# A change to a kernel

A Trainium2 kernel in raw Bass. Each change is traced through the code before it is run; then its result is given, and at the end why.

## The inputs

From the reference program:

~~~python
kernel_name = 'mk_xattn_ffn_d2_seqx_r4_3a98b7'
~~~

The reference program's inputs, by name, type and shape:

~~~text
x: float32 [4, 512, 512]
ctx_2048: float32 [4, 512, 512]
mask_BxS2_bk0: bool [4, 512]
L0_ffn_gate_w: float32 [1408, 512]
L0_ffn_up_w: float32 [1408, 512]
L0_ffn_down_w: float32 [512, 1408]
L0_ffn_gate_s: float32 [1408]
L0_ffn_up_s: float32 [1408]
L0_ffn_down_s: float32 [512]
L1_ffn_w_gate: float32 [2048, 512]
L1_ffn_w_up: float32 [2048, 512]
L1_ffn_w_down: float32 [512, 2048]
~~~

## The kernel

This version passes the check below. Parts that the changes do not touch are left out, as marked.

~~~python
import concourse.bass as bass
from concourse import mybir
from contextlib import ExitStack
T, D, B, S2 = 2048, 512, 4, 512
I0, I1 = 1408, 2048
P = 128
NT = T // P
TPB = NT // B
KD = D // P
C0, C1 = I0 // P, I1 // P
PAIRS = NT // 2
FP8_MAX, ACT_FLOOR, W_FLOOR = 448.0, 1e-4, 1e-6
Q_EPS, LN_EPS = 1e-5, 1e-5
HALF_OFFSET = 1536.0
ROUND_HALF = 2.0 ** 23 + 0x6600
ROUND_WHOLE = 2.0 ** 23 + 0x6600
# ... lines 17 to 22 left out
def fused_blocks(nc, x, ctx_t, ctx_n, mask, gate_t, up_t, down_t, gate_s, up_s, down_s,
                 wg_t, wu_t, wd_t, had512, had128, eye, half, out):
    fp32, bf16, fp16 = mybir.dt.float32, mybir.dt.bfloat16, mybir.dt.float16
# ... lines 26 to 28 left out
    AX = mybir.AxisListType
    RMAX, RADD = bass.bass_isa.ReduceOp.max, bass.bass_isa.ReduceOp.add
    with ExitStack() as ctx:
        def sb(name, shape, dt=fp32):
            return ctx.enter_context(nc.sbuf_tensor(name, shape, dt))
        def sem(name):
            return ctx.enter_context(nc.semaphore(name))
        X = sb("X", [P, NT, D])
        H512 = sb("H512", [P, KD, D], fp16)
# ... lines 38 to 47 stand in the diff
        ds_bc = sb("ds_bc", [P, D])
        one_bf = sb("one_bf", [1, P], bf16)
        ones = sb("ones", [16, P])
        one_f = ones[0:1, :]
        mbias = sb("mbias", [1, B * S2], bf16)
        vrow = sb("vrow", [1, B])
        valid = sb("valid", [P, B])
# ... lines 55 to 60 left out
        cmx = sb("cmx", [P, B, 16])
        cmx_top = sb("cmx_top", [16, B])
        cmx_diag = sb("cmx_diag", [16, B, 16])
        cinv = sb("cinv", [P, B, 16])
        csd = sb("csd", [P, B, 16])
        KB = 256
        arena = sb("arena", [P, 161 * KB])
        def cut(kb, words, dt=fp32):
            a = arena[:, int(kb * KB):int(kb * KB) + words]
            return a if dt == fp32 else a.bitcast(dt)
# ... lines 71 to 75 left out
        ctxT = cut(96, 4096).rearrange("p (e k m) -> p e k m", e=2, k=KD)
        wdq = cut(112, 4096).rearrange("p (e k m) -> p e k m", e=2, k=KD)
        a_xn = [cut(128 + 2 * u, 512) for u in range(2)]
        a_v = [cut(132 + 2 * u, 512) for u in range(2)]
        a_pow = cut(136, 512)
# ... lines 81 to 86 stand in the diff
        hh = cut(34, 2816, fp16).rearrange("p (c m) -> p c m", c=C0)
# ... lines 88 to 94 stand in the diff
        b_mark = [cut(16 + 4 * u, 1024, bf16) for u in range(2)]
        w1raw = [cut(24, 2048), cut(84, 2048)]
        Wg = cut(34, 4096, bf16).rearrange("p (k i) -> p k i", k=KD)
# ... lines 98 to 100 left out
        ctxs = cut(96, 16384).rearrange("p (e t k m) -> p e t k m", e=B, t=2, k=KD)
# ... lines 102 to 125 left out
        a_sm = sb("a_sm", [P, 2, 3, KD])
# ... lines 127 to 129 left out
        ps = ctx.enter_context(nc.psum_tensor("ps", [P, 8, 512], fp32))
        def bank(i):
            return ps[:, i, :]
        def bank4(i):
            return ps[:, i, :].rearrange("p (k m) -> p k m", k=4)
# ... lines 135 to 144 left out
        prep, ones_r, mask_r, wdq_r, eye16 = (
            sem(n) for n in ("prep", "ones_ready", "mask_ready", "wdq_ready", "eye16"))
        ds_ps, ds_r, valid_ps, valid_r = sem("ds_ps"), sem("ds_ready"), sem("valid_ps"), sem("valid_ready")
        c_amax0, c_amax, c_turned, c_top, c_all, c_small, c_scaled, c_grid = (
            sem("c_" + n) for n in ("amax0", "amax", "max_turned", "max_top", "all", "small", "scaled", "grid"))
        st_step, st_rstd = {}, {}
        for g in "abcd":
            st_step[g], st_rstd[g] = sem(g + "_stat"), sem(g + "_rstd")
        a_xn_r, a_smalls, a_v_r, a_round, a_xdq_r, a_tp, a_xT_r, a_mm, a_add = (
            sem("a_" + n) for n in ("xn_ready", "smalls", "v_ready", "rounding", "xdq_ready", "transposed", "xT_ready", "product", "added"))
        b_xn_r, b_tp, b_xh_r, b_xl_r, b_gu, b_sil_r, b_h_r, b_hh_r, b_hl_r, b_dn, b_scaled, b_add = (
            sem("b_" + n) for n in ("xn_ready", "transposed", "xh_ready", "xl_ready", "gate_up", "silu", "hidden", "hid_hi", "hid_lo", "down", "scaled", "added"))
        ctx2_in = sem("ctx2_in")
        c_xn_r, c_tp, c_xT_r, c_sc, c_neg, c_p_r, c_ptp, c_pT_r, c_ro, c_norm, c_add = (
            sem("c_" + n) for n in ("xn_ready", "transposed", "xT_ready", "scores", "neg_max", "probs", "probs_transposed", "pT_ready", "readout", "norm", "added"))
        d_xn_r, d_tp, d_xh_r, d_xl_r, d_f, d_fsm, d_fr, d_qtp, d_qT_r, d_gu, d_sil_r, d_h_r = (
            sem("d_" + n) for n in ("xn_ready", "transposed", "xh_ready", "xl_ready", "fwht", "front_smalls", "front_rounded", "q_transposed", "qT_ready", "gate_up", "silu", "hidden"))
        d_bf0, d_bfp, d_bfl = sem("d_butterfly_first"), sem("d_butterfly_pool"), sem("d_butterfly_last_tile")
        d_hl_r = sem("d_hT_low")
# ... lines 164 to 169 stand in the diff
        def tile_of(t, j):
            return t[:, bass.ds(j, 1), :].rearrange("p a d -> p (a d)")
        def wait(eng, s, v):
            if not isinstance(v, int) or v > 0:
                eng.wait_ge(s, v)
        def tiles(eng, body, lead, lag, start=None, stop=None):
# ... lines 176 to 181 left out
                    body(2 * pair + u, u)
            for k in range(end, NT + lag if stop is None else stop):
# ... lines 184 to 189 stand in the diff
            return t[:, e, :].unsqueeze(2).to_broadcast([P, 16, P])
        def at(k, n):
# ... lines 192 to 213 left out
            return w1_src[2][:, 4 * (n - 8):4 * (n - 8) + 4, :]
        @block.sync
# ... lines 216 to 222 stand in the diff
            sp.dma_start(X[:, 0, :], x_v[:, 0, :]).then_inc(x0_in[0], 16)
            for dst, src in ((mhalf[:, :], half), (I32[:, :], eye)):
                sp.dma_start(dst, src).then_inc(const_in, 16)
            sp.dma_start(X[:, 1, :], x_v[:, 1, :]).then_inc(x0_in[1], 16)
            sp.dma_start(ctxT[:, 0, 3, :], ctx_t[0][3 * P:4 * P, :]).then_inc(cT0_in[3], 16)
            sp.dma_start(X[:, 2:4, :], x_v[:, 2:4, :]).then_inc(x_in[0], 16)
# ... lines 229 to 233 left out
            sp.dma_start(H512[:, :, :], had512.rearrange("(k p) m -> p k m", p=P)).then_inc(had_in, 16)
            x_load(2)
            x_load(3)
            def w1a_load(k):
                if k >= 2:
                    sp.wait_ge(w1a_done, 3 * (k - 1))
# ... lines 240 to 251 stand in the diff
            for e in range(B):
                if e:
                    sp.wait_ge(ctx2_in, 32 * e)
                for t, src in enumerate((ctx_t, ctx_n)):
                    sp.dma_start(ctxs[:, B - 1 - e, t, :, :], src[e].rearrange("(k p) m -> p k m", p=P)).then_inc(ctx2_in, 16)
            sp.wait_ge(w1a_done, 3 * NT)
            sp.wait_ge(b_add, NT)
# ... lines 259 to 328 left out
        def _(act):
# ... lines 330 to 337 left out
            def context_back(e, b):
                act.wait_ge(c_round, rounds_by(e, b))
                for n in range(4):
                    last = nc.scalar.activation(wdq[:, e % 2, b, n * P:n * P + P], wdq[:, e % 2, b, n * P:n * P + P], ACT.Copy,
                                                scale=csd[:, e, 4 * b + n:4 * b + n + 1])
                last.then_inc(wdq_r, 1)
            def a_scale(j):
                u = j % 2
                act.wait_ge(a_smalls, 3 * j + 3)
                wait(act, a_round, 4 * j - 4)
                for b in range(KD):
                    nc.scalar.activation(a_v[u][:, b * P:b * P + P], a_xn[u][:, b * P:b * P + P], ACT.Copy,
                                         scale=a_sm[:, u, 2, b:b + 1]).then_inc(a_v_r, 1)
            def a_back(j):
                u = j % 2
                act.wait_ge(a_round, 4 * j + 4)
                wait(act, a_tp, j - 1)
                for b in range(KD):
                    nc.scalar.activation(a_xdq[u][:, b * P:b * P + P], a_q[u][:, b * P:b * P + P], ACT.Copy,
                                         scale=a_sm[:, u, 1, b:b + 1]).then_inc(a_xdq_r, 1)
            def a_evac(j):
# ... lines 359 to 367 stand in the diff
                                         accum_out=wabs[:, i, k:k + 1]).then_inc(w1a_done, 1)
            def b_evac(j):
                at = j % 4 * P
                act.wait_ge(b_tp, j + 1)
                wait(act, b_gu, C0 * (j // 2 - 1))
                nc.scalar.activation(xhT[:, :, at:at + P], bank4(2 + j % 2), ACT.Copy).then_inc(b_xh_r, 1)
            def b_silu(g, c):
                n = C0 * g + c
                act.wait_ge(b_gu, n + 1)
                wait(act, b_h_r, n - 1)
                nc.scalar.activation(b_sil[n % 2], bank(n % 2)[:, 0:2 * P], ACT.Silu, scale=gs[:, c:c + 1]).then_inc(b_sil_r, 1)
            def b_high(g, c):
                n, at = C0 * g + c, g % 2 * 2 * P
                act.wait_ge(b_h_r, n + 1)
                if c == 0:
# ... lines 383 to 434 stand in the diff
            a_scale(0)
            context_scaled(0, 1)
            context_scaled(0, 2)
            context_scaled(0, 3)
            a_scale(1)
            context_back(0, 0)
# ... lines 441 to 588 left out
        def _(dve):
# ... lines 590 to 600 left out
            def norm(g, j, u, dst, ready):
                r = room[g]
                dve.wait_ge(st_rstd[g], j + 1)
                V.tensor_scalar(dst, tile_of(X, j), mv[r][:, u, 0:1], rstd[r][:, u, :], ALU.subtract, ALU.mult).then_inc(ready, 1)
            def first_context_max(b):
                dve.wait_ge(cT0_in[b], 16)
                V.tensor_reduce(cmx[:, 0, 4 * b:4 * b + 4], ctxT[:, 0, b, :].rearrange("p (n m) -> p n m", m=P), AX.X, ALU.max,
                                apply_absolute_value=True).then_inc(c_amax0, 1)
            def context_max(e):
                dve.wait_ge(cT_in[e], 16)
# ... lines 611 to 622 stand in the diff
                w, grid = wdq[:, e % 2, b, :], ctxT[:, e % 2, b, :]
                dve.wait_ge(c_scaled, 4 * e + b + 1)
                V.tensor_scalar(grid.bitcast(i32), w.bitcast(i32), EXPONENT, None, ALU.bitwise_and).then_inc(c_grid, 1)
                dve.wait_ge(c_grid, 8 * e + 2 * b + 1)
                V.tensor_scalar(grid, grid, E4M3_LEAST, ROUND_E4M3, ALU.max, ALU.mult).then_inc(c_grid, 1)
            def context_rounding(e, b):
                w, grid = wdq[:, e % 2, b, :], ctxT[:, e % 2, b, :]
                dve.wait_ge(c_grid, 8 * e + 2 * b + 2)
                V.tensor_tensor(w, w, grid, ALU.add).then_inc(c_round, 1)
                dve.wait_ge(c_round, rounds_by(e, b) - 1)
                V.tensor_tensor(w, w, grid, ALU.subtract).then_inc(c_round, 1)
            def a_stats(j):
                if j < 2:
                    dve.wait_ge(x0_in[j], 16)
                else:
                    dve.wait_ge(x_in[j // 4], 16)
                stats("a", j, j % 2)
            def a_norm(j):
                u = j % 2
# ... lines 642 to 648 stand in the diff
                                apply_absolute_value=True).then_inc(a_smalls, 1)
                dve.wait_ge(a_smalls, n + 1)
                V.tensor_scalar(back, a, ACT_FLOOR, 1.0 / FP8_MAX, ALU.max, ALU.mult).then_inc(a_smalls, 1)
                dve.wait_ge(a_smalls, n + 2)
                V.reciprocal(to8, back).then_inc(a_smalls, 1)
            def a_grids(j):
                u, n = j % 2, 4 * j
                dve.wait_ge(a_v_r, 4 * j + 4)
                wait(dve, a_round, n)
                V.tensor_scalar(a_pow.bitcast(i32), a_v[u].bitcast(i32), EXPONENT, None, ALU.bitwise_and).then_inc(a_round, 1)
                dve.wait_ge(a_round, n + 1)
                V.tensor_scalar(a_grid, a_pow, E4M3_LEAST, ROUND_E4M3, ALU.max, ALU.mult).then_inc(a_round, 1)
            def a_rounding(j):
                u, n = j % 2, 4 * j
                dve.wait_ge(a_round, n + 2)
# ... lines 664 to 683 stand in the diff
            for b in range(KD):
                first_context_max(b)
            a_stats(1)
            context_top(0)
            a_norm(0)
            context_scales(0)
# ... lines 690 to 703 left out
            V.tensor_copy(I16[:, :], I32[:, :]).then_inc(eye16, 1)
            a_stats(2)
            a_residual(0)
            b_stats(0)
            a_norm(2)
# ... lines 709 to 717 stand in the diff
                V.tensor_scalar(mbias[:, :], mrow[:, :], 1.0, -MASKED, ALU.subtract, ALU.mult).then_inc(mask_r, 1)
            def weight_scales():
                dve.wait_ge(w1a_done, 3 * NT)
                V.tensor_reduce(wsum[:, :], wabs[:, :, :], AX.X, ALU.add).then_inc(prep, 1)
                dve.wait_ge(prep, 2)
                V.tensor_scalar(wscale[:, :], wtot[:, :], 1.0 / (D * I1), Q_EPS, ALU.mult, ALU.max).then_inc(prep, 1)
# ... lines 724 to 726 left out
            def b_hidden(g, c):
                n = C0 * g + c
                dve.wait_ge(b_sil_r, n + 1)
                wait(dve, b_hl_r, n - 1)
                V.scalar_tensor_tensor(b_h[n % 2], bank(n % 2)[:, 2 * P:4 * P], us[:, c:c + 1], b_sil[n % 2],
                                       ALU.mult, ALU.mult).then_inc(b_h_r, 1)
            def h_low(g, c):
                n, at = C0 * g + c, g % 2 * 2 * P
                dve.wait_ge(b_hh_r, n + 1)
                if c == 0:
                    wait(dve, b_dn, 2 * g - 2)
                V.tensor_tensor(hl[:, c, at:at + 2 * P], b_h[n % 2], hh[:, c, at:at + 2 * P], ALU.subtract).then_inc(b_hl_r, 1)
            def round_weights(n, u, i):
# ... lines 740 to 743 left out
                V.scalar_tensor_tensor(W1[:, bass.ds(n, 1), :].rearrange("p a w -> p (a w)"), w1raw[u], thr[:, bass.ds(i, 1)],
                                       b_mark[u], ALU.is_gt, ALU.subtract).then_inc(w1_done, 1)
            def b_down(j):
                t = j % 4
                dve.wait_ge(b_dn, j + 1)
                wait(dve, b_add, j - 1)
                V.tensor_tensor(b_tmp[t % 2], bank(6 + t % 2), ds_bc[:, :], ALU.mult).then_inc(b_scaled, 1)
# ... lines 751 to 832 stand in the diff
            def c_body(k, u):
                w = 1 - u
# ... lines 835 to 1025 left out
        def _(pe):
            M = nc.tensor.matmul
            def transposes(dst, src, eye_sb, done):
                for b in range(KD):
                    last = nc.tensor.transpose(dst[:, b, :], src[:, b * P:b * P + P], eye_sb)
                last.then_inc(done, 1)
            def a_turn(j):
# ... lines 1033 to 1062 stand in the diff
            def gate_up_b(g, c):
                n, at = C0 * g + c, g % 2 * 2 * P
                wait(pe, b_h_r, n - 1)
                for i, W in enumerate((gW, uW)):
                    order = [(part, b) for b in range(KD) for part in (xhT, xlT)]
                    if n == 0:
                        order = [(part, b) for part in (xhT, xlT) for b in range(KD)]
                    for part, b in order:
                        if n == 0 and i == 0 and b == 0:
                            pe.wait_ge(b_xh_r if part is xhT else b_xl_r, 2)
                        last = M(bank(n % 2)[:, 2 * P * i:2 * P * i + 2 * P], W[:, b, c * P:c * P + P], part[:, b, at:at + 2 * P],
                                 start=(b == 0 and part is xhT), stop=(b == KD - 1 and part is xlT))
                last.then_inc(b_gu, 1)
# ... lines 1076 to 1081 stand in the diff
                    for part in (hh, hl):
                        last = M(bank(6 + j % 2), part[:, c, at:at + P], dW[:, c, :],
# ... lines 1084 to 1123 stand in the diff
                w = 1 - u
                if on(k + 1):
                    pe.wait_ge(c_xn_r, k + 2)
                    wait(pe, c_xT_r, k)
                    transposes(bank4(w), c_xn[w], I32[:, :], c_tp)
# ... lines 1129 to 1177 left out
            def q_turn(j):
                pe.wait_ge(d_fr, j + 1)
                for b in range(KD):
                    last = nc.tensor.transpose(qT_bank[:, b, :], drh[:, b, :, 0], I16[:, :])
                last.then_inc(d_qtp, 1)
            def gate_up(k, u, n):
# ... lines 1184 to 1186 left out
                for i, W in enumerate((Wg, Wu)):
                    for b in range(KD):
                        last = M(bank(2 * (n % 2) + i), d_qT[u][:, b, :], W[:, b, D * n:D * n + D],
                                 start=(b == 0), stop=(b == KD - 1))
                last.then_inc(d_gu, 1)
            pe.wait_ge(const_in, 32)
            max_turn(0)
            pe.wait_ge(ones_r, 2)
            max_spread(0)
# ... lines 1196 to 1204 stand in the diff
            b_turn(1)
            pe.wait_ge(gu_in, 32)
            for g in range(PAIRS):
                b_group(g)
            pe.wait_ge(b_scaled, NT)
            pe.wait_ge(valid_r, 1)
# ... lines 1211 to 1345 left out
~~~

## The check

Each version is built for the chip and then run in the instruction-level simulator with its race detector on. The run must end, and the outputs must be finite and agree with the reference within bounds. A version can fail by a data race, a semaphore race, a deadlock, NaN or inf, wrong values, a read of memory that it has not written, or a refusal by the build. The simulator fills memory that was never written with NaN and refuses most reads of bytes that still belong to an earlier tile.

## Change 1, to the kernel above

~~~diff
--- before.py
+++ after.py
@@ -38,10 +38,11 @@
         I32 = sb("I32", [P, P])
         I16 = sb("I16", [P, P], fp16)
         mhalf = sb("mhalf", [P, 1])
-        bn, mv, carrier, ve, rstd = {}, {}, {}, {}, {}
+        bn, mv, carrier, ve, rstd, shift = {}, {}, {}, {}, {}, {}
         for r in ("a", "b"):
             bn[r], mv[r], carrier[r] = sb("bn_" + r, [P, 2, 6]), sb("mv_" + r, [P, 2, 2]), sb("carrier_" + r, [P, 2])
             ve[r], rstd[r] = sb("ve_" + r, [P, 2, 1]), sb("rstd_" + r, [P, 2, 1])
+            shift[r] = sb("shift_" + r, [P, 2, 1])
         room = {"a": "a", "b": "b", "c": "a", "d": "b"}
         gs = sb("gs", [P, C0])
         us = sb("us", [P, C0])
@@ -81,6 +82,8 @@
         a_grid = cut(138, 512)
         a_t = cut(140, 512)
         a_q = [cut(142 + 2 * u, 512) for u in range(2)]
+        a_qh = [cut(142 + 2 * u, 256, fp16) for u in range(2)]
+        a_xqT = [cut(150 + 2 * u, 256, fp16).rearrange("p (k m) -> p k m", k=KD) for u in range(2)]
         a_xdq = [cut(146 + 2 * u, 512) for u in range(2)]
         a_xT = [cut(150 + 2 * u, 512).rearrange("p (k m) -> p k m", k=KD) for u in range(2)]
         w1a = [cut(84 + 6 * u, 1536).rearrange("p (w m) -> p w m", w=3) for u in range(2)]
@@ -88,7 +91,8 @@
         hl = cut(45, 2816, fp16).rearrange("p (c m) -> p c m", c=C0)
         xhT = cut(56, 1024, fp16).rearrange("p (k m) -> p k m", k=KD)
         xlT = cut(60, 1024, fp16).rearrange("p (k m) -> p k m", k=KD)
-        b_xn = [cut(64 + 2 * t, 512) for t in range(4)]
+        b_xn = [cut(64 + 2 * u, 512) for u in range(2)]
+        b_xh, b_xl = ([cut(kb + u, 256, fp16) for u in range(2)] for kb in (68, 70))
         b_sil = [cut(72 + 2 * u, 256) for u in range(2)]
         b_h = [cut(76 + 2 * u, 256) for u in range(2)]
         b_tmp = [cut(80 + 2 * u, 512) for u in range(2)]
@@ -164,6 +168,10 @@
         d_htp, d_hT_r, d_y, d_Y_r, d_ysm, d_yr, d_yqtp, d_yqT_r, d_dn, d_add = (
             sem("d_" + n) for n in ("h_transposed", "hT_ready", "y_product", "odd_chunks_ready", "y_smalls", "y_rounded", "yq_transposed", "yqT_ready", "down", "added"))
         d_yq_r, d_yT = sem("d_yq_ready"), [sem("d_yT_first_half"), sem("d_yT_second_half")]
+        a_shift, b_shift = sem("a_shift"), sem("b_shift")
+        a_qT, b_hT = ([sem(f"{n}_turned{u}") for u in range(2)] for n in ("a_queue", "b_queue"))
+        a_part = sem("a_part_added")
+        c_hi_r, c_lo_r = sem("c_high"), sem("c_low")
         out_done = sem("out_done")
         x_v = x.rearrange("(t p) d -> p t d", p=P)
         out_v = out.rearrange("(t p) d -> p t d", p=P)
@@ -184,6 +192,8 @@
                 body(k, k % 2)
         def rounds_by(e, b):
             return 8 * e + 2 * b + 2
+        def context_part(e, b, low):
+            return ctxT[:, e % 2, b, :].bitcast(fp16)[:, D * low:D * low + D]
         def blocks(t, e):
             return t[:, e, :, :].rearrange("p k (n m) -> p (k n) m", m=P)
         def spread(t, e):
@@ -216,7 +226,7 @@
         def _(sp):
             def ctx_load(e):
                 if e >= 2:
-                    sp.wait_ge(wdq_r, KD * (e - 1))
+                    sp.wait_ge(a_mm, TPB * (e - 1))
                 sp.dma_start(ctxT[:, e % 2, :, :], ctx_t[e].rearrange("(k p) m -> p k m", p=P)).then_inc(cT_in[e], 16)
             def x_load(e):
                 sp.dma_start(X[:, TPB * e:TPB * e + TPB, :], x_v[:, TPB * e:TPB * e + TPB, :]).then_inc(x_in[e], 16)
@@ -240,12 +250,37 @@
                 for i in range(2):
                     sp.dma_start(w1a[k % 2][:, i, :], w1_src[i][:, k // 4, D * (k % 4):D * (k % 4) + D]).then_inc(w1a_in[k % 2], 16)
                 sp.dma_start(w1a[k % 2][:, 2, :], w1_src[2][:, k, :]).then_inc(w1a_in[k % 2], 16)
-            for k in range(NT):
-                if k == 2:
-                    ctx_load(2)
-                elif k == 5:
-                    ctx_load(3)
+            def a_turn(j):
+                u = j % 2
+                sp.wait_ge(a_round, 4 * j + 4)
+                sp.wait_ge(a_mm, j - 1)
+                sp.dma_start_transpose(a_xqT[u], a_qh[u]).then_inc(a_qT[u], 16)
+            def b_turn(j):
+                u, at = j % 2, j % 4 * P
+                sp.wait_ge(b_xh_r, j + 1)
+                wait(sp, b_gu, C0 * (j // 2 - 1))
+                sp.dma_start_transpose(xhT[:, :, at:at + P], b_xh[u]).then_inc(b_hT[u], 16)
+                sp.wait_ge(b_xl_r, j + 1)
+                sp.dma_start_transpose(xlT[:, :, at:at + P], b_xl[u]).then_inc(b_hT[u], 16)
+            def b_group(g):
+                n0, n1 = 2 * g + 2, 2 * g + 3
+                sums = (0, 0, 3, 5, 8, 10, 13, 16, 16)
+                a_turn(n0)
+                if sums[g] + 0 < sums[g + 1] and sums[g] + 0 + 2 < NT:
+                    w1a_load(sums[g] + 2)
+                a_turn(n1)
+                if sums[g] + 1 < sums[g + 1] and sums[g] + 1 + 2 < NT:
+                    w1a_load(sums[g] + 3)
+                b_turn(n0)
+                if sums[g] + 2 < sums[g + 1] and sums[g] + 2 + 2 < NT:
+                    w1a_load(sums[g] + 4)
+                b_turn(n1)
+                if g in (0, 2):
+                    ctx_load(2 + g // 2)
+            for k in range(2):
                 w1a_load(k)
+            for g in range(PAIRS - 1):
+                b_group(g)
             sp.wait_ge(mask_r, 2)
             sp.wait_ge(ds_ps, 1)
             sp.wait_ge(a_add, NT)
@@ -359,9 +394,24 @@
                 act.wait_ge(a_tp, j + 1)
                 wait(act, a_mm, j - 1)
                 nc.scalar.activation(a_xT[j % 2], bank4(4), ACT.Copy).then_inc(a_xT_r, 1)
+            def a_normal(j):
+                act.wait_ge(a_shift, j - 1)
+                wait(act, a_v_r, 4 * j - 4)
+                nc.scalar.activation(a_xn[j % 2], tile_of(X, j), ACT.Identity, bias=shift["a"][:, j % 2, :],
+                                     scale=rstd["a"][:, j % 2, :]).then_inc(a_xn_r, 1)
+            def b_normal(j):
+                u = j % 2
+                act.wait_ge(b_shift, j - 1)
+                act.wait_ge(b_xl_r, j - 1)
+                nc.scalar.activation(b_xn[u], tile_of(X, j), ACT.Identity, bias=shift["b"][:, u, :],
+                                     scale=rstd["b"][:, u, :]).then_inc(b_xn_r, 1)
+                act.wait_ge(b_xn_r, j + 1)
+                wait(act, b_hT[u], 32 * (j // 2 - 1))
+                nc.scalar.activation(b_xh[u], b_xn[u], ACT.Copy).then_inc(b_xh_r, 1)
+            def context_high(e, b):
+                act.wait_ge(wdq_r, KD * e + b + 1)
+                nc.scalar.activation(context_part(e, b, 0), wdq[:, e % 2, b, :], ACT.Copy).then_inc(c_hi_r, 1)
             def weight_sums(k):
-                if k >= NT:
-                    return
                 act.wait_ge(w1a_in[k % 2], 48 * (k // 2) + 48)
                 for i in range(3):
                     nc.scalar.activation(w1a[k % 2][:, i, :], w1a[k % 2][:, i, :], ACT.Abs,
@@ -383,52 +433,92 @@
                     wait(act, b_dn, 2 * g - 2)
                 nc.scalar.activation(hh[:, c, at:at + 2 * P], b_h[n % 2], ACT.Copy).then_inc(b_hh_r, 1)
             def b_group(g):
-                n0, n1, more = 2 * g + 2, 2 * g + 3, g + 1 < PAIRS
-                odd, e, following = g % 2 == 1, (g + 2) // 2, (g + 3) // 2
-                sums = (0, 0, 3, 5, 8, 10, 13, 16)
-                for c in range(C0):
-                    b_silu(g, c)
-                    if c >= 1:
-                        b_high(g, c - 1)
-                    if more:
-                        if c == 2:
-                            a_back(n0)
-                        if c == 4:
-                            a_evac(n0)
-                            a_scale(n1)
-                        if c == 7:
-                            a_back(n1)
-                        if c == 9:
-                            a_evac(n1)
-                        if g == 0 and c in (3, 5, 6, 9):
-                            context_scaled(1, (3, 5, 6, 9).index(c))
-                        if g == 1 and c in (3, 5):
-                            context_back(1, 2 + c // 5)
-                        if g in (3, 5) and c == 0:
-                            context_back(e, 3)
-                        if c in (0, 6, 9):
-                            k = sums[g] + (0, 6, 9).index(c)
-                            if k < sums[g + 1]:
-                                weight_sums(k)
-                    elif c == 6:
-                        act.wait_ge(valid_ps, 1)
-                        nc.scalar.activation(valid[:, :], bank(2)[:, 0:B], ACT.Copy).then_inc(valid_r, 1)
-                b_high(g, C0 - 1)
-                if more:
-                    if odd and following < B:
-                        for b in range(KD):
-                            context_scaled(following, b)
-                    elif g in (2, 4):
-                        for b in range(3):
-                            context_back(e, b)
-                    elif g == 0:
-                        context_back(1, 0)
-                    if n0 + 2 < NT:
-                        a_scale(n0 + 2)
-                    b_evac(n0)
-                    b_evac(n1)
-                    if g == 0:
-                        context_back(1, 1)
+                more, odd, e, following, n0, n1 = g + 1 < PAIRS, g % 2 == 1, (g + 2) // 2, (g + 3) // 2, 2 * g + 2, 2 * g + 3
+                sums = (0, 0, 3, 5, 8, 10, 13, 16, 16)
+                b_silu(g, 0)
+                if g in (3, 5):
+                    context_back(e, 3)
+                    context_high(e, 3)
+                if g == 0:
+                    context_high(0, 0)
+                b_silu(g, 1)
+                b_high(g, 0)
+                if g == 1:
+                    context_back(1, 2)
+                    context_high(1, 2)
+                if g == 0:
+                    context_high(0, 1)
+                b_silu(g, 2)
+                b_high(g, 1)
+                if g == 0:
+                    context_high(0, 2)
+                b_silu(g, 3)
+                b_high(g, 2)
+                if g == 1:
+                    context_back(1, 3)
+                    context_high(1, 3)
+                if g == 0:
+                    context_high(0, 3)
+                if more:
+                    a_normal(n1)
+                if g == 0:
+                    context_scaled(1, 0)
+                b_silu(g, 4)
+                b_high(g, 3)
+                if sums[g] < sums[g + 1]:
+                    weight_sums(sums[g])
+                b_silu(g, 5)
+                b_high(g, 4)
+                if more:
+                    a_scale(n1)
+                if g == 0:
+                    context_scaled(1, 1)
+                b_silu(g, 6)
+                b_high(g, 5)
+                if g == 0:
+                    context_scaled(1, 2)
+                if not more:
+                    act.wait_ge(valid_ps, 1)
+                    nc.scalar.activation(valid[:, :], bank(6)[:, 0:B], ACT.Copy).then_inc(valid_r, 1)
+                b_silu(g, 7)
+                b_high(g, 6)
+                if sums[g] + 1 < sums[g + 1]:
+                    weight_sums(sums[g] + 1)
+                b_silu(g, 8)
+                b_high(g, 7)
+                if g == 0:
+                    context_scaled(1, 3)
+                b_silu(g, 9)
+                b_high(g, 8)
+                if more:
+                    b_normal(n0)
+                b_silu(g, 10)
+                b_high(g, 9)
+                if sums[g] + 2 < sums[g + 1]:
+                    weight_sums(sums[g] + 2)
+                b_high(g, 10)
+                if more:
+                    b_normal(n1)
+                if n0 + 2 < NT:
+                    a_normal(n0 + 2)
+                    a_scale(n0 + 2)
+                if g == 0:
+                    context_back(1, 0)
+                    context_high(1, 0)
+                    context_back(1, 1)
+                    context_high(1, 1)
+                if not odd and e < B and g:
+                    context_back(e, 0)
+                    context_high(e, 0)
+                    context_back(e, 1)
+                    context_high(e, 1)
+                    context_back(e, 2)
+                    context_high(e, 2)
+                if odd and following < B:
+                    context_scaled(following, 0)
+                    context_scaled(following, 1)
+                    context_scaled(following, 2)
+                    context_scaled(following, 3)
             for b in range(KD - 1):
                 act.dma_start(ctxT[:, 0, b, :], ctx_t[0][b * P:b * P + P, :]).then_inc(cT0_in[b], 16)
             context_scaled(0, 0)
@@ -611,12 +701,12 @@
                 V.tensor_reduce(cmx[:, e, :], blocks(ctxT, e % 2), AX.X, ALU.max, apply_absolute_value=True).then_inc(c_amax, 1)
             def context_top(e):
                 dve.wait_ge(c_turned, e + 1)
-                V.tensor_reduce(cmx_top[:, e:e + 1], ps[0:16, 2, 0:P], AX.X, ALU.max).then_inc(c_top, 1)
+                V.tensor_reduce(cmx_top[:, e:e + 1], ps[0:16, 6, 0:P], AX.X, ALU.max).then_inc(c_top, 1)
                 dve.wait_ge(c_top, 2 * e + 1)
                 V.tensor_scalar(cmx_diag[:, e, :], I32[0:16, 0:16], cmx_top[:, e:e + 1], None, ALU.mult).then_inc(c_top, 1)
             def context_scales(e):
                 dve.wait_ge(c_all, e + 1)
-                V.tensor_scalar(csd[:, e, :], ps[:, 2, 256:272], W_FLOOR, 1.0 / FP8_MAX, ALU.max, ALU.mult).then_inc(c_small, 1)
+                V.tensor_scalar(csd[:, e, :], ps[:, 6, 256:272], W_FLOOR, 1.0 / FP8_MAX, ALU.max, ALU.mult).then_inc(c_small, 1)
                 dve.wait_ge(c_small, 2 * e + 1)
                 V.reciprocal(cinv[:, e, :], csd[:, e, :]).then_inc(c_small, 1)
             def context_grid(e, b):
@@ -642,7 +732,9 @@
                 wait(dve, a_v_r, 4 * j - 4)
                 wait(dve, a_xdq_r, 4 * j - 4)
                 norm("a", j, u, a_xn[u], a_xn_r)
-                n = 3 * j
+                a_smalls_of(j)
+            def a_smalls_of(j):
+                u, n = j % 2, 3 * j
                 a, back, to8 = (a_sm[:, u, i, :] for i in range(3))
                 dve.wait_ge(a_xn_r, j + 1)
                 V.tensor_reduce(a, a_xn[u].rearrange("p (b m) -> p b m", m=P), AX.X, ALU.max,
@@ -664,20 +756,41 @@
                 V.tensor_tensor(a_t, a_v[u], a_grid, ALU.add).then_inc(a_round, 1)
                 dve.wait_ge(a_round, n + 3)
                 wait(dve, a_xdq_r, 4 * j - 4)
-                V.tensor_tensor(a_q[u], a_t, a_grid, ALU.subtract).then_inc(a_round, 1)
+                if j >= 4:
+                    dve.wait_ge(a_qT[u], 16 * (j // 2 - 1))
+                V.tensor_tensor(a_q[u] if j < 2 else a_qh[u], a_t, a_grid, ALU.subtract).then_inc(a_round, 1)
             def a_residual(j):
                 dve.wait_ge(a_mm, j + 1)
                 V.tensor_tensor(tile_of(X, j), tile_of(X, j), bank(5), ALU.add).then_inc(a_add, 1)
+            def a_parts(j, half):
+                u = j % 2
+                for b in (2 * half, 2 * half + 1):
+                    if b == 0:
+                        dve.wait_ge(a_mm, j + 1)
+                    else:
+                        dve.wait_ge(a_part, 3 * (j - 2) + b)
+                    V.scalar_tensor_tensor(tile_of(X, j), bank(2 + b), a_sm[:, u, 1, b:b + 1], tile_of(X, j),
+                                           ALU.mult, ALU.add).then_inc(a_add if b == KD - 1 else a_part, 1)
+            def center(g, j, done):
+                r, u = room[g], j % 2
+                dve.wait_ge(st_rstd[g], j + 1)
+                V.scalar_tensor_tensor(shift[r][:, u, :], mv[r][:, u, 0:1], -1.0, rstd[r][:, u, :],
+                                       ALU.mult, ALU.mult).then_inc(done, 1)
             def b_stats(j):
                 dve.wait_ge(a_add, j + 1)
                 stats("b", j, j % 2)
             def b_norm(j):
                 wait(dve, b_tp, j - 3)
-                norm("b", j, j % 2, b_xn[j % 4], b_xn_r)
+                norm("b", j, j % 2, b_xn[j % 2], b_xn_r)
+            def first_low(j):
+                dve.wait_ge(b_xh_r, j + 1)
+                V.tensor_tensor(xlT[:, :, j * P:j * P + P], bank4(2 + j), xhT[:, :, j * P:j * P + P], ALU.subtract).then_inc(b_xl_r, 1)
             def b_low(j):
-                at = j % 4 * P
                 dve.wait_ge(b_xh_r, j + 1)
-                V.tensor_tensor(xlT[:, :, at:at + P], bank4(2 + j % 2), xhT[:, :, at:at + P], ALU.subtract).then_inc(b_xl_r, 1)
+                V.tensor_tensor(b_xl[j % 2], b_xn[j % 2], b_xh[j % 2], ALU.subtract).then_inc(b_xl_r, 1)
+            def context_low(e, b):
+                dve.wait_ge(c_hi_r, KD * e + b + 1)
+                V.tensor_tensor(context_part(e, b, 1), wdq[:, e % 2, b, :], context_part(e, b, 0), ALU.subtract).then_inc(c_lo_r, 1)
             V.memset(ones[:, :], 1.0).then_inc(ones_r, 1)
             V.memset(one_bf[:, :], 1.0).then_inc(ones_r, 1)
             a_stats(0)
@@ -709,9 +822,9 @@
             b_norm(0)
             a_residual(1)
             b_stats(1)
-            b_low(0)
+            first_low(0)
             b_norm(1)
-            b_low(1)
+            first_low(1)
             def mask_rows():
                 dve.wait_ge(row_in, 64)
                 V.tensor_reduce(vrow[:, :], mrow[:, :].rearrange("p (e m) -> p e m", e=B), AX.X, ALU.max).then_inc(mask_r, 1)
@@ -751,82 +864,127 @@
                 dve.wait_ge(b_scaled, j + 1)
                 V.tensor_tensor(tile_of(X, j), tile_of(X, j), b_tmp[t % 2], ALU.add).then_inc(b_add, 1)
             def b_group(g):
-                n0, n1, more = 2 * g + 2, 2 * g + 3, g + 1 < PAIRS
-                odd, e, following = g % 2 == 1, (g + 2) // 2, (g + 3) // 2
-                for c in range(C0):
-                    if c == 0 and g:
-                        b_down(2 * g - 1)
-                    b_hidden(g, c)
-                    if c >= 1:
-                        h_low(g, c - 1)
-                    if more:
-                        if c == 0:
-                            a_grids(n0)
-                        if c == 1:
-                            a_rounding(n0)
-                        if c == 2:
-                            a_stats(n1)
-                        if c == 3:
-                            a_norm(n1)
-                        if c == 5:
-                            a_grids(n1)
-                        if c == 6:
-                            a_rounding(n1)
-                        if c == 7:
-                            a_residual(n0)
-                            b_stats(n0)
-                        if c == 9:
-                            b_norm(n0)
-                        if g == 0:
-                            if c == 0:
-                                context_top(1)
-                            if c == 2:
-                                context_scales(1)
-                            if c == 4:
-                                context_grid(1, 0)
-                            if c == 8:
-                                context_rounding(1, 0)
-                            if c == 10:
-                                context_grid(1, 1)
-                        elif g == 1 and c in (2, 4):
-                            context_rounding(1, 1 + c // 2)
-                        elif not odd and e < B:
-                            if c in (4, 6, 8):
-                                context_grid(e, c // 2 - 2)
-                                context_rounding(e, c // 2 - 2)
-                        if odd and following < B:
-                            if c == 6:
-                                context_max(following)
-                            if c == 9:
-                                context_top(following)
-                        if g == 6 and c == 6:
-                            mask_rows()
-                    elif c == 2:
-                        weight_scales()
-                h_low(g, C0 - 1)
+                more, odd, e, following, n0, n1 = g + 1 < PAIRS, g % 2 == 1, (g + 2) // 2, (g + 3) // 2, 2 * g + 2, 2 * g + 3
+                if more:
+                    a_grids(n0)
+                    a_rounding(n0)
+                if g:
+                    b_down(2 * g - 1)
+                b_hidden(g, 0)
+                if g == 0:
+                    context_top(1)
+                if g in (3, 5):
+                    context_low(e, 3)
+                if g == 1:
+                    context_rounding(1, 2)
+                    context_rounding(1, 3)
+                if g == 0:
+                    context_low(0, 0)
+                    context_grid(1, 0)
+                    context_grid(1, 1)
+                b_hidden(g, 1)
+                h_low(g, 0)
+                if g == 0:
+                    context_low(0, 1)
+                    context_low(0, 2)
+                if more:
+                    a_stats(n1)
+                if g == 1:
+                    context_low(1, 2)
+                b_hidden(g, 2)
+                h_low(g, 1)
+                if g == 0:
+                    context_scales(1)
+                    context_low(0, 3)
+                if more:
+                    center("a", n1, a_shift)
+                if g == 1:
+                    context_low(1, 3)
+                if not more:
+                    weight_scales()
+                b_hidden(g, 3)
+                h_low(g, 2)
+                if more:
+                    a_smalls_of(n1)
+                if not odd and e < B and g:
+                    context_grid(e, 0)
+                    context_rounding(e, 0)
+                b_hidden(g, 4)
+                h_low(g, 3)
+                if g == 0:
+                    context_grid(1, 2)
+                b_hidden(g, 5)
+                h_low(g, 4)
+                if more:
+                    a_grids(n1)
+                if not odd and e < B and g:
+                    context_grid(e, 1)
+                    context_rounding(e, 1)
+                if more:
+                    a_parts(n0, 0)
+                b_hidden(g, 6)
+                h_low(g, 5)
+                if more:
+                    a_parts(n0, 1)
+                    a_rounding(n1)
+                if g == 6:
+                    mask_rows()
+                b_hidden(g, 7)
+                h_low(g, 6)
+                if more:
+                    b_stats(n0)
+                if odd and following < B:
+                    context_max(following)
+                if g == 0:
+                    context_rounding(1, 0)
+                b_hidden(g, 8)
+                h_low(g, 7)
+                if more:
+                    center("b", n0, b_shift)
+                if odd and following < B:
+                    context_top(following)
+                if not odd and e < B and g:
+                    context_grid(e, 2)
+                    context_rounding(e, 2)
+                b_hidden(g, 9)
+                h_low(g, 8)
+                if more:
+                    a_parts(n1, 0)
+                    b_low(n0)
+                b_hidden(g, 10)
+                h_low(g, 9)
+                if more:
+                    a_parts(n1, 1)
+                h_low(g, 10)
                 if odd and following < B:
                     context_scales(following)
                 if more:
-                    a_residual(n1)
                     b_stats(n1)
-                    if n0 + 2 < NT:
-                        a_stats(n0 + 2)
-                    b_norm(n1)
-                    if n0 + 2 < NT:
-                        a_norm(n0 + 2)
-                    if g == 0:
-                        context_rounding(1, 1)
-                        dve.wait_ge(ds_r, 1)
-                    elif not odd and e < B:
-                        context_grid(e, 3)
-                    b_low(n0)
+                if n0 + 2 < NT:
+                    a_stats(n0 + 2)
+                if more:
+                    center("b", n1, b_shift)
+                if n0 + 2 < NT:
+                    center("a", n0 + 2, a_shift)
+                if more:
                     b_low(n1)
+                if n0 + 2 < NT:
+                    a_smalls_of(n0 + 2)
+                if g == 0:
+                    context_rounding(1, 1)
+                    context_grid(1, 3)
+                    context_low(1, 0)
+                    context_low(1, 1)
+                if not odd and e < B and g:
+                    context_grid(e, 3)
+                    context_rounding(e, 3)
+                    context_low(e, 0)
+                    context_low(e, 1)
+                    context_low(e, 2)
+                if g == 0:
+                    dve.wait_ge(ds_r, 1)
+                if more:
                     b_down(2 * g)
-                    if g == 0:
-                        context_grid(1, 2)
-                        context_grid(1, 3)
-                    elif not odd and e < B:
-                        context_rounding(e, 3)
             context_max(1)
             for g in range(PAIRS):
                 b_group(g)
@@ -1033,30 +1191,41 @@
                 pe.wait_ge(a_xdq_r, 4 * j + 4)
                 wait(pe, a_xT_r, j)
                 transposes(bank4(4), a_xdq[j % 2], I32[:, :], a_tp)
-            def a_product(j):
-                e, u = j // 4, j % 2
+            def first_product(j):
                 pe.wait_ge(a_xT_r, j + 1)
                 wait(pe, a_add, j)
                 for b in range(KD):
-                    if e == 0 or j % 4 == 0:
-                        pe.wait_ge(wdq_r, KD * e + b + 1)
-                    last = M(bank(5), a_xT[u][:, b, :], wdq[:, e % 2, b, :], start=(b == 0), stop=(b == KD - 1))
+                    if j == 0:
+                        pe.wait_ge(wdq_r, b + 1)
+                    last = M(bank(5), a_xT[j][:, b, :], wdq[:, 0, b, :], start=(b == 0), stop=(b == KD - 1))
+                last.then_inc(a_mm, 1)
+            def a_product(j):
+                e, u = j // 4, j % 2
+                pe.wait_ge(a_qT[u], 16 * (j // 2))
+                pe.wait_ge(a_add, j)
+                for b in range(KD):
+                    if j == 2 or j % 4 == 0:
+                        pe.wait_ge(c_lo_r, KD * e + b + 1)
+                    for low in range(2):
+                        last = M(bank(2 + b), a_xqT[u][:, b, :], context_part(e, b, low), start=(low == 0), stop=(low == 1))
                 last.then_inc(a_mm, 1)
             def max_turn(e):
                 if e == 0:
                     pe.wait_ge(c_amax0, KD)
                 else:
                     pe.wait_ge(c_amax, e)
-                nc.tensor.transpose(ps[0:16, 2, 0:P], cmx[:, e, :], I32[:, :]).then_inc(c_turned, 1)
+                if e >= 2:
+                    pe.wait_ge(b_scaled, 4 * e - 7)
+                nc.tensor.transpose(ps[0:16, 6, 0:P], cmx[:, e, :], I32[:, :]).then_inc(c_turned, 1)
             def max_spread(e):
                 pe.wait_ge(c_top, 2 * e + 2)
-                M(ps[:, 2, 256:272], ones[:, :], cmx_diag[:, e, :], start=True, stop=True).then_inc(c_all, 1)
+                M(ps[:, 6, 256:272], ones[:, :], cmx_diag[:, e, :], start=True, stop=True).then_inc(c_all, 1)
             def b_turn(j):
                 pe.wait_ge(b_xn_r, j + 1)
                 wait(pe, b_xl_r, j - 1)
-                if j % 2 == 0:
-                    pe.wait_ge(c_small, 2 * (1 if j == 2 else min((j + 4) // 4, B - 1) if j else 0) + 2)
-                transposes(bank4(2 + j % 2), b_xn[j % 4], I32[:, :], b_tp)
+                if j == 0:
+                    pe.wait_ge(c_small, 2)
+                transposes(bank4(2 + j % 2), b_xn[j % 2], I32[:, :], b_tp)
             def fill_wait(spare, n):
                 for _ in range(n):
                     M(bank(spare)[:, 0:P], I32[:, :], I32[:, :], start=True, stop=True)
@@ -1076,6 +1245,8 @@
             def b_down(j):
                 g, at = j // 2, j % 4 * P
                 wait(pe, b_scaled, j - 1)
+                if j == 0 or j % 4 == 2 and (j + 6) // 4 < B:
+                    pe.wait_ge(c_small, 2 * max((j + 6) // 4, 1) + 2)
                 for c in range(C0):
                     if j % 2 == 0:
                         pe.wait_ge(b_hl_r, C0 * g + c + 1)
@@ -1084,40 +1255,41 @@
                                  start=(c == 0 and part is hh), stop=(c == C0 - 1 and part is hl))
                 last.then_inc(b_dn, 1)
             def b_group(g):
-                n0, n1, more = 2 * g + 2, 2 * g + 3, g + 1 < PAIRS
-                odd, following = g % 2 == 1, (g + 3) // 2
+                more, odd, following, n0, n1 = g + 1 < PAIRS, g % 2 == 1, (g + 3) // 2, 2 * g + 2, 2 * g + 3
                 if g:
-                    pe.wait_ge(b_xl_r, 2 * g + 2)
-                for c in range(C0):
-                    gate_up_b(g, c)
-                    if more:
-                        if c == 4:
-                            a_turn(n0)
-                        if c == 6:
-                            a_product(n0)
-                        if g == 0 and c == 2:
-                            max_spread(1)
-                        if c == 9:
-                            a_turn(n1)
-                        if c == 10:
-                            a_product(n1)
-                        if g == 0 and c == 0:
-                            max_turn(1)
-                        if odd and following < B and c == 8:
-                            max_turn(following)
-                        if odd and following < B and c == 10:
-                            max_spread(following)
-                    elif c == 4:
-                        pe.wait_ge(mask_r, 2)
-                        M(bank(2)[:, 0:B], one_f, vrow[:, :], start=True, stop=True).then_inc(valid_ps, 1)
+                    for u in range(2):
+                        pe.wait_ge(b_hT[u], 32 * g)
+                gate_up_b(g, 0)
+                if g == 0:
+                    max_turn(1)
+                gate_up_b(g, 1)
+                gate_up_b(g, 2)
+                if g == 0:
+                    max_spread(1)
+                gate_up_b(g, 3)
+                gate_up_b(g, 4)
+                if not more:
+                    pe.wait_ge(mask_r, 2)
+                    M(bank(6)[:, 0:B], one_f, vrow[:, :], start=True, stop=True).then_inc(valid_ps, 1)
+                if more:
+                    a_product(n0)
+                gate_up_b(g, 5)
+                gate_up_b(g, 6)
+                gate_up_b(g, 7)
+                gate_up_b(g, 8)
+                if odd and following < B:
+                    max_turn(following)
+                if more:
+                    a_product(n1)
+                gate_up_b(g, 9)
+                gate_up_b(g, 10)
+                if odd and following < B:
+                    max_spread(following)
                 if g == 0:
                     pe.wait_ge(dn_in, 16)
                     pe.wait_ge(ds_r, 1)
                 b_down(2 * g)
-                if more:
-                    b_turn(n0)
-                    b_turn(n1)
-                else:
+                if not more:
                     c_body(-1, 1)
                 b_down(2 * g + 1)
             def c_body(k, u):
@@ -1196,9 +1368,9 @@
             pe.wait_ge(row_in, 64)
             M(bank(7), one_f, ds_row[:, :], start=True, stop=True).then_inc(ds_ps, 1)
             a_turn(0)
-            a_product(0)
+            first_product(0)
             a_turn(1)
-            a_product(1)
+            first_product(1)
             pe.wait_ge(eye16, 1)
             b_turn(0)
             fill_wait(0, 12)
~~~

### Trace

1. The hunks in diff order.
- Buffers: a `shift` dict with two `[P, 2, 1]` tiles. Arena cuts `a_qh` (142, 144 KiB), `a_xqT` (150, 152), `b_xn` cut from four to two (64, 66), `b_xh` (68, 69), `b_xl` (70, 71).
- Semaphores: `a_shift`, `b_shift`, `a_qT[2]`, `b_hT[2]`, `a_part`, `c_hi_r`, `c_lo_r`.
- `context_part` views `ctxT` as fp16 halves.
- SP: `ctx_load` waits on `a_mm`. DMA transposes `a_turn` and `b_turn` are added, and the `w1a` loads are interleaved with them.
- ACT: `a_normal`, `b_normal` and `context_high` are new, and `b_group` is rewritten.
- DVE: context maxima move from bank 2 to bank 6. `a_smalls_of`, `a_parts`, `center`, `first_low` and `context_low` are new. `a_rounding` writes `a_qh` for j ≥ 2, and `b_group` is rewritten.
- PE: `first_product`, and `a_product` into banks 2 to 5. Maxima and the valid row go to bank 6, `b_down` waits on `c_small`, and `b_group` is rewritten.

2. Arena aliasing. `a_xqT[u]` lies over `a_xT[u]`. Is an old reader still live? SP has `sp.wait_ge(a_mm, j - 1)`: for j = 2 that is 1, so `first_product(0)` is done; for j = 3 it is 2. `a_qh[u]` lies over `a_q[u]`, and the write for j = 2 waits on `a_xdq_r` ≥ 4, so `a_back(0)` has finished. `b_xn` ends at KiB 68, `b_xh` fills 68 and 69, `b_xl` fills 70 and 71, and `b_sil` starts at 72. No overlap.

3. The `ctxT` halves. `context_high(0, b)` writes over the grid. It waits on `wdq_r` ≥ b + 1, which follows `context_back`, which waited on `c_round` ≥ 2b + 2, so both reads of the grid are over. `ctx_load(2)` overwrites slot 0 after `a_mm` ≥ 4, meaning products 0 to 3 are done; product 2 itself waited on `c_lo_r` up to 4. Closed.

4. Banks 2 to 5. `a_product(2)` writes bank 2, last used by `b_turn(0)` and read by `b_evac(0)` and `first_low(0)`. `c_lo_r` ≥ 1 comes from a DVE instruction queued after both `first_low` calls, which themselves waited on `b_xh_r`. The Trainium skill's PSUM page gives the VectorE queue as strict FIFO. Banks 4 and 5 are covered by the PE's earlier waits on `a_xT_r` and by `a_add` ≥ 2. For later products, `pe.wait_ge(a_add, j)` covers all four banks, since `a_add` is raised by block 3, which is chained through `a_part`: for j = 2 the waits are 1, 2, 3, and for j = 3 they are 4, 5, 6. Closed.

5. Bank 6. `max_turn(1)` follows the `c_small` ≥ 2 wait of `b_turn(0)`. `b_down(0)` waits on `c_small` ≥ 4, `b_down(2)` on 6 and `b_down(6)` on 8. `max_turn(2)` needs `b_scaled` ≥ 1 and `max_turn(3)` needs 5, which are tiles 0 and 4. The valid row in group 7 follows `gate_up_b(7, 4)`, n = 81, whose `b_h_r` ≥ 80 follows DVE `b_down(12)`. `b_down(14)` starts after a `b_h_r` ≥ 86 wait, and that hidden needed a silu issued after the ACT copy of `valid`. These orders hold.

6. Transposes. All come from SP and are 2-byte with 128 partitions, so they form one stream; the Trainium skill's DMA page warns of two transposing streams. `a_product(2)` waits on `a_qT[0]` ≥ 16, and product 4 on 32. `b_hT[u]` gets two increments of 16 per tile, so group 1's wait of 32 on each means both parts of tiles 2 and 3 have landed.

7. Counts of the new shift semaphores. Who raises them? Only `center(g, j, done)`, one step per call. For "b", group 0 calls `center("b", n0, b_shift)` with n0 = 2, giving 1, then n1 = 3, giving 2. `b_normal(j)` waits on `b_shift` ≥ j − 1: 1 for j = 2 and 2 for j = 3. This matches.

8. For "a", the DVE still normalizes tile 2 itself: the preamble prints `a_norm(2)`, and no `center` for tile 2 is added there. The first call is `center("a", n1, a_shift)` in group 0, with n1 = 3, giving 1. The next is `center("a", n0 + 2, a_shift)` at the end of group 0, tile 4, giving 2. So tile j's shift is ready at count j − 2.

9. Does `a_normal` wait on that count? It has `act.wait_ge(a_shift, j - 1)`. For j = 3 that is 2, one more than tile 3's own step. Can the second step arrive while ACT waits? ACT calls `a_normal(3)` in group 0 after `b_silu(0, 3)` and `b_high(0, 2)`, ahead of `b_silu(0, 4)`.

10. DVE in group 0: `center("a", 3)` after `h_low(0, 1)`, then `b_hidden(0, 3)`, `h_low(0, 2)`, `a_smalls_of(3)`. The last begins `dve.wait_ge(a_xn_r, j + 1)`, which is 4. Tiles 0, 1 and 2 give at most 3, and the fourth step is `a_normal(3)` itself. DVE stops there, and `center("a", 4)` lies many instructions further down the same queue. Even without this wait, `b_hidden(0, 4)` would need `b_sil_r` ≥ 5, which ACT issues only after `a_normal(3)`.

11. Could another path raise `a_shift`? The semaphore is created in this change and appears only in `a_normal` and as the argument of the two `center` calls, so no unchanged left-out line can raise it. ACT waits on DVE's `a_shift` = 2 and DVE waits on ACT's `a_xn_r` = 4, on every schedule.

12. Remaining places: in group 0 PE would also starve, since `a_qT[1]` for tile 3 needs `a_round` 16. The valid-row and `c_small` waits lie beyond the stop. No race, illegal operand or unwritten read appeared in the printed lines ahead of it. The forecast is a hang in group 0: the wait in `a_normal` uses the count suited to the "b" family, although the "a" family begins its shifts at tile 3.

Verdict before the run: it deadlocks (chance of passing: 3 in 100).

### Result

The version deadlocked.

~~~text
DeadlockException: Deadlock detected!
simulate(): machine quiescent with 62 timeline(s) still parked — deadlock:
  core 0 I-2407: parked on SemWait { wait: SyncWait { sync_type: semaphore, id: 142, ant_name: Some("c_scaled"), wait_mode: sem_ge_imm, wait_value: Some(5), wait_reg: None }, receive_overhead_ns: 7 }
  core 0 I-395: parked on SemWait { wait: SyncWait { sync_type: semaphore, id: 144, ant_name: Some("a_stat"), wait_mode: sem_ge_imm, wait_value: Some(16), wait_reg: None }, receive_overhead_ns: 35 }
[cut]
~~~

## Trying a fix

I-2407 waits for `c_scaled` 5, the first wait of `context_grid(1, 0)`. The change puts that call before `b_hidden(0, 1)` on DVE, while ACT issues `context_scaled(1, 0)` only after `b_high(0, 2)`, which needs `b_hidden(0, 2)`. `context_scales(1)` is behind it too. I-395 waits for `a_stat` 16, likely tile 3's statistics, since `a_stats(3)` is behind the stop. `context_grid(1, 2)` repeats the slip: `context_scaled(1, 2)` follows `b_high(0, 5)`, yet the grid precedes `b_hidden(0, 5)`. Step 9's `a_shift` count is a further cycle. Each grid needs a place after the hidden chunks its scaling requires, in block order; `a_normal` needs count j - 2. Moving the DVE calls leaves ACT's order whole and still precedes each rounding.

~~~diff
--- before.py
+++ after.py
@@ -396,5 +396,5 @@
                 nc.scalar.activation(a_xT[j % 2], bank4(4), ACT.Copy).then_inc(a_xT_r, 1)
             def a_normal(j):
-                act.wait_ge(a_shift, j - 1)
+                act.wait_ge(a_shift, j - 2)
                 wait(act, a_v_r, 4 * j - 4)
                 nc.scalar.activation(a_xn[j % 2], tile_of(X, j), ACT.Identity, bias=shift["a"][:, j % 2, :],
@@ -881,6 +881,4 @@
                 if g == 0:
                     context_low(0, 0)
-                    context_grid(1, 0)
-                    context_grid(1, 1)
                 b_hidden(g, 1)
                 h_low(g, 0)
@@ -913,5 +911,6 @@
                 h_low(g, 3)
                 if g == 0:
-                    context_grid(1, 2)
+                    context_grid(1, 0)
+                    context_grid(1, 1)
                 b_hidden(g, 5)
                 h_low(g, 4)
@@ -938,4 +937,5 @@
                 if g == 0:
                     context_rounding(1, 0)
+                    context_grid(1, 2)
                 b_hidden(g, 8)
                 h_low(g, 7)
~~~

After `h_low(0, 3)`, `b_h_r` is 5, enough for ACT to reach `context_scaled(1, 1)`; after `h_low(0, 6)`, scaling 2 has been issued. Grid order stays 0, 1, 2, 3, so the `c_grid` counts hold. `a_normal(3)` and `a_normal(4)` now match shifts 1 and 2. The recounted later groups show no further cycle. The risk is a race or a wrong value that the early stop hid, above all in left-out waits on `wdq` or the statistics. Chance of passing: 68 in 100.

The patched version deadlocked.

~~~text
DeadlockException: Deadlock detected!
simulate(): machine quiescent with 58 timeline(s) still parked — deadlock:
  core 0 I-2595: parked on SemWait { wait: SyncWait { sync_type: semaphore, id: 156, ant_name: Some("a_xdq_ready"), wait_mode: sem_ge_imm, wait_value: Some(12), wait_reg: None }, receive_overhead_ns: 11 }
  core 0 I-403: parked on SemWait { wait: SyncWait { sync_type: semaphore, id: 144, ant_name: Some("a_stat"), wait_mode: sem_ge_imm, wait_value: Some(24), wait_reg: None }, receive_overhead_ns: 35 }
  core 0 I-405: parked on DeviceAcquire { device: Engine { engine: Pool, component: WAIT_STAGE }, role: OTHER, parts: DeviceParts { mask: 65535, mode: 0 } }
  core 0 I-407: parked on DeviceAcquire { device: Engine { engine: Pool, component: WAIT_STAGE }, role: OTHER, parts: DeviceParts { mask: 65535, mode: 0 } }
[cut]
~~~

### A second try, on top of the first

The first cycles are gone; another that they hid now shows. I-2595 waits for `a_xdq_ready` 12, which is `4 * j - 4` in `a_rounding(4)`, opening group 1 on DVE. Only `a_back` raises that semaphore, four per tile, and the change removed its calls from the ACT `b_group`. `a_back` is left for tiles 0 and 1 alone, the two that PE turns from `a_xdq`, so the count stays at 8. I-403's `a_stat` 24 and the parked Pool instructions likely await tile 5's statistics, queued behind that wait. The old wait can remain for tiles 2 and 3, whose `a_qh` lies over the `a_q` that `a_back` read. From tile 4 the only reader is the DMA transpose, which the `a_qT[u]` wait already covers. An `else` keeps each wait with its own reader; restoring `a_back` would undo the change.

~~~diff
--- before.py
+++ after.py
@@ -756,7 +756,8 @@
                 V.tensor_tensor(a_t, a_v[u], a_grid, ALU.add).then_inc(a_round, 1)
                 dve.wait_ge(a_round, n + 3)
-                wait(dve, a_xdq_r, 4 * j - 4)
                 if j >= 4:
                     dve.wait_ge(a_qT[u], 16 * (j // 2 - 1))
+                else:
+                    wait(dve, a_xdq_r, 4 * j - 4)
                 V.tensor_tensor(a_q[u] if j < 2 else a_qh[u], a_t, a_grid, ALU.subtract).then_inc(a_round, 1)
             def a_residual(j):
~~~

Tiles 2 and 3 wait for 4 and 8, both reached; tile 4 waits for `a_qT[0]` 16, which SP's `a_turn(2)` supplied, and each later tile for the transpose two tiles back. No overwrite of `a_qh` loses its guard. Groups 1 to 7 recount without another stale count in printed lines. The risk lies in left-out waits on retired steps such as `b_tp`, and in races or values beyond this stop. Chance of passing: 72 in 100.

The patched version passed the check.

The run confirms the patch through the simulator; the patched version was not run on a chip. The cycles of the three grids and of `a_shift` are gone, and so is the wait for `a_xdq_r` 12. That last wait is no cycle, though the second try calls it one: nothing raises the semaphore past 8. What is given up is the early issue of three grids, which could never have run there. The first try's "The recounted later groups show no further cycle" overlooked this stop: `a_rounding(4)` waited on a retired step. The readings of both `a_stat` waits rest on left-out lines. No run tested a hunk alone.

## Why change 1 failed

The deciding rule is the code's waits plus in-order queues, the FIFO that the Trainium skill's PSUM page gives ScalarE and VectorE: no wait may precede, on its own queue, a step its increment needs. Before the change `context_scales(1)` stood at `c == 2`, `context_grid(1, 0)` at `c == 4`, and `a_back` ran for every tile. A kept wait needs a live producer. A chip would hang too, since the waits form a cycle; not run there.

The trace in hindsight. The outcome was reached by an earlier stop than the trace gave: the run stops at `context_grid(1, 0)`, before step 10's point. Steps 8 and 9 decided the forecast, and their `a_shift` cycle is real by the printed lines, though no run stopped at it; the patched version has `j - 2`.

False: step 10, "DVE stops there": it stops before `b_hidden(0, 1)`, at `c_scaled` 5. Step 11, "ACT waits on DVE's `a_shift` = 2 and DVE waits on ACT's `a_xn_r` = 4, on every schedule": ACT stops at `b_high(0, 1)` wanting `b_h_r` 2, and neither wait is reached. Step 12, PE "would also starve, since `a_qT[1]`": it stops at `gate_up_b(0, 3)`, wanting `b_h_r` 2.

Step 2 tested `a_xdq_r` at j = 2 only; j = 4 asks 12. The failing run could test steps 2 to 7 only in part; the patched version keeps the lines they rest on, apart from the `a_xdq_r` wait from tile 4 on, and passed.

To carry over. When a rewrite interleaves calls on several in-order queues, walk each queue from its first new instruction and, for every wait, check that the increment's own predecessors do not sit behind that wait; retest kept waits whose producer calls were removed.
